# GpSimd gather loop: a fixed-length memset on a new SBUF tensor paces the indirect gathers

A Trainium2 kernel in raw Bass, reviewed for correctness before it was run.

## The reference

~~~python
import numpy as np
import jax
import jax.numpy as jnp
def _softmax(x, axis=-1):
    return jax.nn.softmax(x, axis=axis)
def _gelu(x):
    return jax.nn.gelu(x, approximate=True)
def _silu(x):
    return jax.nn.silu(x)
def _sigmoid(x):
    return jax.nn.sigmoid(x)
def _layernorm(x, axis=-1, eps=1e-05):
    m = jnp.mean(x, axis=axis, keepdims=True)
    v = jnp.var(x, axis=axis, keepdims=True)
    return (x - m) / jnp.sqrt(v + eps)
def _scatter_add(tgt, idx, src, axis=0):
    return tgt.at[idx].add(src)
def _segment_sum(src, seg, n):
    return jax.ops.segment_sum(src, seg, n)
kernel_name = 'mk_gnn_preln_d1_gnn_r8_93fdd7'
def setup_inputs(seed: int=0):
    np.random.seed(seed)
    _w = jnp.asarray
    def _rec_inputs():
        import jax
        import jax.numpy as jnp
        _gk = jax.random.key(seed)
        x = -0.000202 + 1 * jax.random.normal(jax.random.fold_in(_gk, 1), (6250, 128), jnp.float32)
        _s = jax.random.randint(jax.random.fold_in(_gk, 2), (100000,), 0, 6250, jnp.int32)
        _d = jax.random.randint(jax.random.fold_in(_gk, 3), (100000,), 0, 6250, jnp.int32)
        _loop = jnp.arange(6250, dtype=jnp.int32)
        src = jnp.concatenate([_s, _d, _loop])
        dst = jnp.concatenate([_d, _s, _loop])
        _o = jnp.argsort(dst, stable=True)
        src = src[_o]
        dst = dst[_o]
        edge_type_3 = jax.random.randint(jax.random.fold_in(_gk, 12), (206250,), 0, 3, jnp.int32)
        node_type_3 = jax.random.randint(jax.random.fold_in(_gk, 13), (6250,), 0, 3, jnp.int32)
        return (x, src, dst, edge_type_3, node_type_3)
    x, src, dst, edge_type_3, node_type_3 = _rec_inputs()
    def _L0_gnn_setup():
        import jax, jax.numpy as jnp
        import numpy as np
        N_NODES = 6250
        N_EDGES = 100000
        D = 128
        T = 3
        NODE_IN = D + T * D
        key = jax.random.key(seed)
        ks = jax.random.split(key, 8)
        scale = 0.05
        return {'node_feature': jax.random.normal(ks[0], (N_NODES, D), jnp.float32), 'W_e': jax.random.normal(ks[1], (T, D, D), jnp.float32) * scale, 'b_e': jnp.zeros((T, D), jnp.float32), 'W_n': jax.random.normal(ks[2], (T, D, NODE_IN), jnp.float32) * scale, 'b_n': jnp.zeros((T, D), jnp.float32), 'edge_src': jax.random.randint(ks[3], (N_EDGES,), 0, N_NODES, jnp.int32), 'edge_dst': jax.random.randint(ks[4], (N_EDGES,), 0, N_NODES, jnp.int32), 'edge_type': jax.random.randint(ks[5], (N_EDGES,), 0, T, jnp.int32), 'node_type': jax.random.randint(ks[6], (N_NODES,), 0, T, jnp.int32)}
    _L0_gnn_all = _L0_gnn_setup()
    _L0_gnn_in = {k: v for k, v in _L0_gnn_all.items() if k in ('W_e', 'b_e', 'W_n', 'b_n')}
    del _L0_gnn_all
    return {'x': x, 'src': src, 'dst': dst, 'edge_type_3': edge_type_3, 'node_type_3': node_type_3, 'L0_gnn_W_e': _L0_gnn_in['W_e'], 'L0_gnn_b_e': _L0_gnn_in['b_e'], 'L0_gnn_W_n': _L0_gnn_in['W_n'], 'L0_gnn_b_n': _L0_gnn_in['b_n']}
def reference(x, src, dst, edge_type_3, node_type_3, L0_gnn_W_e, L0_gnn_b_e, L0_gnn_W_n, L0_gnn_b_n):
    import jax
    import jax.numpy as jnp
    def _L0_gnn_ref(node_feature, W_e, b_e, W_n, b_n, edge_src, edge_dst, edge_type, node_type):
        import jax, jax.numpy as jnp
        import numpy as np
        N_NODES = 6250
        N_EDGES = 100000
        D = 128
        T = 3
        NODE_IN = D + T * D
        N, Din = node_feature.shape
        n_types = W_e.shape[0]
        out_dim = W_e.shape[1]
        src = node_feature[edge_src]
        parts = [jax.nn.relu(node_feature)]
        for t in range(n_types):
            msg = jax.nn.relu(src @ W_e[t].T + b_e[t])
            msg = jnp.where((edge_type == t)[:, None], msg, jnp.zeros((), msg.dtype))
            parts.append(jax.ops.segment_sum(msg, edge_dst, num_segments=N))
        agg = jnp.concatenate(parts, axis=1)
        updated = jnp.zeros((N, out_dim), node_feature.dtype)
        for t in range(n_types):
            o = agg @ W_n[t].T + b_n[t]
            updated = jnp.where((node_type == t)[:, None], o, updated)
        return updated + node_feature
    h = jnp.maximum(_layernorm(x, axis=-1), 0.0)
    x = x + _L0_gnn_ref(h, L0_gnn_W_e, L0_gnn_b_e, L0_gnn_W_n, L0_gnn_b_n, src, dst, edge_type_3, node_type_3)
    return x
_drawn_inputs = setup_inputs
def setup_inputs(seed=0):
    import zlib
    import numpy as np
    out = dict(_drawn_inputs(seed))
    spreads = {'L0_gnn_b_e': (0.0, 0.1), 'L0_gnn_b_n': (0.0, 0.1)}
    factors = {}
    for name, (base, spread) in spreads.items():
        noise = np.random.default_rng([zlib.crc32(name.encode()), seed]).standard_normal(out[name].shape)
        drawn = base * np.exp(spread * noise) if base else spread * noise
        out[name] = jnp.asarray(drawn.astype(out[name].dtype))
    for name, factor in factors.items():
        out[name] = (out[name] * factor).astype(out[name].dtype)
    return out
~~~

## The kernel before

This version passed the check below.

Parts that the change does not touch are left out, as marked.

~~~python
import concourse.bass as bass
from concourse import mybir
from contextlib import ExitStack
F32 = mybir.dt.float32
I32 = mybir.dt.int32
BF16 = mybir.dt.bfloat16
F16 = mybir.dt.float16
ALU = mybir.AluOpType
ACT = mybir.ActivationFunctionType
AX_X = mybir.AxisListType.X
P = 128
T = 3
EPS = 1e-5
TPG = 4
GE = TPG * P
UN = 4
HN = 8
MN = 8
CHUNKS = (8, 24)
XB = 4
DEVIATE = (6, 23)
FAR = 1 << 20
PAD_SRC = 2666666
PAD_TYPE = -T * PAD_SRC
BATCHES = 23
BW = 2
WT = 15
WE = WT * P
LEAD = 2
SLOTS = 6
OFF = (0, 3, 9, 11)
WID = (8, 8, 7, 9)
WS = 9
MID = 9
WG = 20
D_OFF = (0, 4, 9, 13, 17, 21, 25, 29, 33, 37, 40, 44, 48, 51, 55)
D_WID = (9, 9, 7, 7, 7, 7, 6, 6, 6, 7, 8, 7, 8, 9, 9)
D_WS = 9
D_MID = 27
D_AT = (0, 7, 12)
ROUND = 12582912.0
SL = 64
CUT = (0, 10, 20, 29, 39, 48, 56, 64)
UNITS = ((0, 1), (2, 3), (4, 5, 6))
OWN = ((0, 1, 2, 3), (5, 6, 7, 8), (10, 11, 12, 13, 14))
CROSS = (4, 9)
BG = BW * len(UNITS)
HALF = 64
LEFT = 32
HB = 49
HOTS = 3
WIDE = 8
WAKE = 10
MC = 7
SLOPE = 15.5
SLACK = 64
AHEAD = 72
def build(nc, x, src, dst, etype, ntype, w_e, b_e, w_n, b_n, out):
    N, D = x.shape
    E = src.shape[0]
    NB = -(-N // P)
    NF = N // P
    NR = N - NF * P
    NR16 = NR // 16 * 16
    G = -(-E // GE)
    GF = E // GE
    ER = E - GF * GE
    TD = T * D
    NW = BATCHES * BW
    E0 = E - NW * WE
    LR = LEAD + NW
    GD = -(-E0 // GE)
    NS = GD
    SF = E0 // GE
    SR = E0 - SF * GE
    PIECES = len(CUT) - 1
    NQ = T * BATCHES
    NA = LEFT + NB * P + SL
    NP = D // P + T
    SB_ = 2
    GB = SB_ + 1
    ES = SB_ * GE
    WC = (WT + 1) // 2
    EW = ES + WC * P
    JT = HB * D_WS
    COUNT = (P, GD - P)
    assert D == P and NR and ER and GF == G - 1 and NB == MC * 7 and NB == HB
    assert SF == GD - 1 and SR and LR <= HALF and LR % 16 == 0 and BW * SL <= 128 and max(D_WID) == D_WS and WT % 2 == 1
    assert HB * max(z - a for a, z in zip(CUT, CUT[1:])) <= 512 and CUT[-1] == SL
    assert 5 * EW <= T * NA and EW % 4 == 0 and OFF[-1] + WS == WG and D_OFF[-1] + D_WS == SL and T * JT < 2048
    assert LEFT >= D_MID and SLOPE * G * 1.0 <= N and P < GD <= 2 * P
    table = nc.dram_tensor("message_table", [NB * P, TD], F32, kind="Internal").ap()
    table_rows = table.rearrange("n (t d) -> (n t) d", t=T)
    kept_planes = nc.dram_tensor("kept_planes", [(T - 1) * MC, P, MC * 3 * D], BF16, kind="Internal").ap()
    own_hT = nc.dram_tensor("own_hT", [NB, D, P], F32, kind="Internal").ap()
    D0, D1 = 1, NS - 7
    def group_at(s):
        return NS - 1 - s
    DENSE = [("build", k) for k in range(BG)]
    for q in range(1, NQ):
        for k in range(BG):
            DENSE += [("build", q * BG + k), ("prod", (q - 1) * MC + k)]
        DENSE += [("prod", (q - 1) * MC + c) for c in range(BG, MC)]
    DENSE += [("prod", (NQ - 1) * MC + c) for c in range(MC)]
    EARLY = BG
    SIZE = {"prod": 3, "finish": 9}
    BUILD_SIZE = (2, 2, 3)
    def size(piece):
        kind, i = piece
        return BUILD_SIZE[i % 3] if kind == "build" else SIZE[kind]
    def dealt(finishing):
        steps = range(D0, D1 + 1)
        left = sum(size(piece) for piece in DENSE[EARLY:])
        share = (left + SIZE["finish"] * sum(finishing.count(s) for s in steps)) / len(steps)
        hand, at, room = {}, EARLY, 0.0
        for s in steps:
            room += share - SIZE["finish"] * finishing.count(s)
            z = at
            while z < len(DENSE) and (room >= size(DENSE[z]) / 2 or s == D1):
                room -= size(DENSE[z])
                z += 1
            hand[s], at = DENSE[at:z], z
        return hand
    def touches(g, i):
        return SLOPE * g - SLACK - MID <= (i + 1) * P - 1 and SLOPE * g + AHEAD + WG > i * P
    def wide_touches(w, i):
        first = SLOPE / TPG * (E0 // P + w * WT)
        return first - SLACK - D_MID <= (i + 1) * P - 1 and first + AHEAD + SL > i * P
    def plan(hand):
        at = {i: s for s in range(D0, D1 + 1) for kind, i in hand[s] if kind == "prod"}
        last = [at[q * MC + MC - 1] for q in range(NQ)]
        wide_done = [last[NQ - BATCHES + w // BW] + 2 for w in range(NW)]
        ready = [max([s for s in range(NS) if touches(group_at(s), i)] + [wide_done[w] for w in range(NW) if wide_touches(w, i)])
                 for i in range(NB)]
        order = sorted(range(NB), key=lambda i: (ready[i], i))
        fin = []
        for i in order:
            apart = 1 if fin and fin[-1] > last[NQ - 2] + 2 else 2
            after = 0 if ready[i] > D1 else 1
            fin.append(max(ready[i] + after, fin[-1] + apart if fin else 0))
        return at, last, ready, order, fin
    HAND = dealt([])
    for _ in range(6):
        HAND = dealt([f + 1 for f in plan(HAND)[4]])
    PROD_STEP, LAST, READY, ORDER, FIN = plan(HAND)
    def pieces(s):
        return HAND.get(s, [])
    LATE = [j for j in range(NB) if FIN[j] > LAST[NQ - 2] + 2]
    SECOND = LATE[1::2]
    def bank_last(j):
        return max([k for k in range(j) if (k in SECOND) == (j in SECOND)], default=None)
    STEPS = FIN[-1] + 3
    ADD_S, ADD_D, THROUGH = [], [], []
    n = 0
    for s in range(STEPS):
        for q in range(NQ):
            if LAST[q] + 2 == s:
                n += BW
                ADD_D.append(n)
        if s < NS:
            n += 1
            ADD_S.append(n)
        THROUGH.append(n)
    def sums_of(s):
        return [q for q in range(NQ) if LAST[q] + 1 == s]
    def turns_of(s):
        return [q for q in range(NQ) if LAST[q] + 1 == s]
    def adds_of(s):
        return [q for q in range(NQ) if LAST[q] + 2 == s]
    def fin_at(s):
        return [j for j in range(NB) if FIN[j] == s]
    SPLIT = (-1, -1, -1, 0, 0, 0, 2)
    def splits_at(s):
        return [m for m in range(MC) if SPLIT[m] == s]
    def kept_step(k):
        t, c = divmod(k, MC)
        a, z = (PROD_STEP[t * BATCHES * MC] if t else SPLIT[-1]) + 5, PROD_STEP[((t + 1) * BATCHES - 2) * MC]
        return a + (z - 6 - a) * c // (MC - 1)
    KEEP = [kept_step(k) for k in range((T - 1) * MC)]
    FETCH = [PROD_STEP[((k // MC + 1) * BATCHES - 1) * MC + k % MC] for k in range((T - 1) * MC)]
    def keeps_at(s):
        return [k for k in range((T - 1) * MC) if KEEP[k] == s]
    def fetches_at(s):
        return [k for k in range((T - 1) * MC) if FETCH[k] == s]
    with ExitStack() as ctx:
        def sb(name, shape, dt=F32):
            return ctx.enter_context(nc.sbuf_tensor(name, shape, dt))
        def sem(name):
            return ctx.enter_context(nc.semaphore(name))
        acc = sb("acc", [P, T, NA])
        nodes = acc[:, :, LEFT:LEFT + NB * P]
        flat = acc[:, :, :].rearrange("p t n -> p (t n)")
        mem = sb("mem", [P, NB * 3 * D // 2])
        planes = mem[:, :].bitcast(BF16).rearrange("p (h v d) -> p h v d", h=NB, v=3)
        rows = sb("rows", [P, SLOTS, TPG, D])
        def prep(a, k):
            return a[:, k * EW:(k + 1) * EW]
        def near(a):
            return a[:, 0:ES].rearrange("p (b j) -> p b j", b=SB_)
        def far(a):
            return a[:, ES:EW]
        e_src, e_dst, e_typ = (prep(flat, k).bitcast(I32) for k in range(3))
        e_rel = prep(flat, 3).bitcast(I32)
        e_ok = prep(flat, 4)
        e_idx = rows[:, 0:SB_, :, :].rearrange("p s u d -> p s (u d)")
        e_key = prep(mem, 0)
        FW = EW - ES
        e_jlo = mem[:, EW:EW + 2 * FW].rearrange("p (a j) -> p a j", a=2)
        e_hi = mem[:, EW + 2 * FW:EW + 3 * FW].bitcast(I32)
        spare = mem[:, EW + 3 * FW:]
        AB = HB * BW * SL
        KEPT = [u for own in OWN for u in own]
        JW = HB * sum(D_WID[u] for u in KEPT)
        JAT = {u: HB * sum(D_WID[v] for v in KEPT if v < u) for u in KEPT}
        JB = max(AB, NB * D)
        arena = sb("arena", [P, JB + -(-JW // 2)])
        counts = [arena[:, a * AB // 2:(a + 1) * AB // 2].bitcast(F16).rearrange("p (h c) -> p h c", h=HB)
                  for a in range(2)]
        jhot = arena[:, JB:].bitcast(BF16)
        xb = arena[:, 0:NB * D]
        wn_raw = arena[:, NB * D:NB * D + T * NP * D].rearrange("p (t i) -> p t i", t=T)
        lhot = sb("lhot", [P, len(KEPT), P], BF16)
        jmid = {u: sb(f"jmid{u}", [P, 2, HB * D_WID[u]], BF16) for u in CROSS}
        lmid = {u: sb(f"lmid{u}", [P, 2, P], BF16) for u in CROSS}
        onehot = sb("onehot", [P, 4, TPG, T * WS])
        iota_c = sb("iota_c", [P, 1])
        iota_j = sb("iota_j", [P, HB * D_WS], F16)
        iota_l = sb("iota_l", [P, P], F16)
        ident = sb("ident", [P, P])
        lo = sb("lo", [P, GB])
        mid = sb("mid", [P, GB])
        bound = sb("bound", [P, GB])
        all_ok = sb("all_ok", [P, 1])
        row_ok = sb("row_ok", [P, GB])
        rest_row = sb("rest_row", [1, 1])
        idx = sb("idx", [P, NS, TPG], I32)
        key = sb("key", [P, GD, TPG], F16)
        jkey = sb("jkey", [P, NW, 2 * WC])
        lkey = sb("lkey", [P, NW, 2 * WC])
        col_s = sb("col_s", [1, -(-GD // 4) * 4], I32)
        col_d = sb("col_d", [1, BATCHES, 4], I32)
        flag = sb("flag", [1, 4], I32)
        we_raw = spare[:, 0:TD].rearrange("p (t i) -> p t i", t=T)
        bias = [spare[0:3, (1 + k) * TD:(2 + k) * TD] for k in range(2)]
        bias_p = spare[0:3, 3 * TD:5 * TD].rearrange("t (k o) -> t k o", k=2)
        bias_h = spare[0:3, 5 * TD:6 * TD].bitcast(BF16).rearrange("t (k o) -> t k o", k=2)
        nt_raw = spare[:, 7 * TD:7 * TD + P].bitcast(I32)
        nt_f = spare[:, 7 * TD + P:7 * TD + 2 * P]
        iota_p = spare[:, 7 * TD + 2 * P:7 * TD + 3 * P]
        e_aux = spare[:, 7 * TD + 3 * P:7 * TD + 6 * P].bitcast(I32).rearrange("p (a j) -> p a j", a=3)
        consts_at = 7 * TD + 6 * P
        off_v = spare[:, consts_at:consts_at + WC]
        wid_v = spare[:, consts_at + WC:consts_at + 2 * WC]
        upper = spare[:, consts_at + 2 * WC:consts_at + 2 * WC + 1]
        firsts = spare[:, consts_at + 2 * WC + 1:consts_at + 2 * WC + 4]
        weT = sb("weT", [P, TD])
        wnT = sb("wnT", [P, NP, TD])
        be_all = sb("be_all", [P, TD], BF16)
        bn_all = sb("bn_all", [P, TD], BF16)
        ones = sb("ones", [P, P], BF16)
        pick = sb("pick", [3, 2])
        ntT = sb("ntT", [P, NB])
        mask = sb("mask", [P, T, NB])
        stats = sb("stats", [P, 4, 6])
        mv = sb("mv", [P, NB, 2])
        std = sb("std", [P, NB])
        rstd = sb("rstd", [P, NB])
        nbias = sb("nbias", [P, NB])
        eps = sb("eps", [P, 1])
        zero = sb("zero", [P, 1])
        warm = sb("warm", [P, 1])
        work = sb("work", [P, 3 * MC * D + 4 * D])
        msg = work[:, 0:4 * TD].rearrange("p (s t) -> p s t", s=4)
        more = rows[:, SB_:SLOTS, :, :].rearrange("p s u d -> p (s u d)")
        def msg_at(i):
            s = i % MN
            return msg[:, s, :] if s < UN else more[:, (s - UN) * TD:(s - UN + 1) * TD]
        h = work[:, 4 * TD:4 * TD + 4 * D].rearrange("p (s d) -> p s d", s=4)
        hT = work[:, 4 * TD + 4 * D:4 * TD + 12 * D].rearrange("p (s d) -> p s d", s=HN)
        st = [work[:, a * MC * D:(a + 1) * MC * D].rearrange("p (h d) -> p h d", h=MC) for a in range(3)]
        raw = st[0]
        made = work[:, MC * D:MC * D + MC * 3 * D // 2].bitcast(BF16).rearrange("p (h v d) -> p h v d", h=MC, v=3)
        hT_own = work[:, 3 * MC * D:3 * MC * D + 4 * D].rearrange("p (s d) -> p s d", s=4)
        fb_h_own = work[:, 0:D]
        fb_hT_own = work[:, D:2 * D]
        xr = sb("xr", [P, 4, D])
        slots = sb("slots", [BW * SL, 2, D])
        ps = [ctx.enter_context(nc.psum_tensor(f"ps{i}", [P, 512], F32)) for i in range(8)]
        psT = ps[0:2]
        psH = [ps[2], ps[3], ps[6], ps[7]]
        psE = ps[4:6]
        psS = ps[0]
        psI = ps[1]
        psB = ps[2:5]
        psQ = ps[5:7]
        psF = ps[7]
        def sums_bank(j):
            return psQ[(NQ - 2) % 2] if j in SECOND else psF
        edges_in = sem("edges_in")
        x_in = [sem(f"x_in{i}") for i in range(3)]
        we_in = sem("we_in")
        wn_in = sem("wn_in")
        bias_in = sem("bias_in")
        small_in = sem("small_in")
        zeroed = sem("zeroed")
        consts = sem("consts")
        windows = sem("windows")
        lead_ok = sem("lead_ok")
        ident_ok = sem("ident_ok")
        types_ok = sem("types_ok")
        bias_ok = sem("bias_ok")
        pads = sem("pads")
        xpad = sem("xpad")
        dv = sem("dv")
        w_t = sem("w_t")
        w_c = sem("w_c")
        stat = sem("stat")
        var_ok = sem("var_ok")
        std_ok = sem("std_ok")
        norm_ok = sem("norm_ok")
        idx_ok = sem("idx_ok")
        key_ok = sem("key_ok")
        jkey_ok = sem("jkey_ok")
        low_ok = sem("low_ok")
        turn_t = sem("turn_t")
        turn_a = sem("turn_a")
        turn_d = sem("turn_d")
        ok_all = sem("ok_all")
        edge_done = sem("edge_done")
        ctl_ok = sem("ctl_ok")
        acc_zero = sem("acc_zero")
        h_ok = sem("h_ok")
        h_t = sem("h_t")
        hT_ok = sem("hT_ok")
        tab_mm = sem("tab_mm")
        tab_msg = [sem(f"tab_msg{i}") for i in range(UN)]
        tab_out = [sem(f"tab_out{i}") for i in range(MN)]
        landed = [sem(f"landed{i}") for i in range(SLOTS)]
        hot_ok = sem("hot_ok")
        grp_mm = sem("grp_mm")
        acc_add = sem("acc_add")
        m_in = [sem(f"m_in{i}") for i in range(3)]
        m_top = sem("m_top")
        m_rest = sem("m_rest")
        m_mid = sem("m_mid")
        m_low = sem("m_low")
        k_in = sem("k_in")
        k_top = sem("k_top")
        k_rest = sem("k_rest")
        k_mid = sem("k_mid")
        k_low = sem("k_low")
        k_out = sem("k_out")
        plane_in = [sem(f"plane_in{c}") for c in range(MC)]
        dhot_ok = sem("dhot_ok")
        d_build = sem("d_build")
        d_count = sem("d_count")
        d_prod = sem("d_prod")
        d_sum = sem("d_sum")
        d_turn = sem("d_turn")
        x_ld = [sem(f"x_ld{i}") for i in range(4)]
        o_st = [sem(f"o_st{i}") for i in range(4)]
        hT_out = [sem(f"hT_out{i}") for i in range(HN)]
        hT_ld = [sem(f"hT_ld{i}") for i in range(4)]
        fin_mm = sem("fin_mm")
        fin_part = sem("fin_part")
        fin_ok = sem("fin_ok")
        fb_free = sem("fb_free")
        fb_in = sem("fb_in")
        fb_go = sem("fb_go")
        fb_land = sem("fb_land")
        fb_hot = sem("fb_hot")
        fb_mm = sem("fb_mm")
        fb_add = sem("fb_add")
        fb_iota = sem("fb_iota")
        fb_zero = sem("fb_zero")
        fb_x = sem("fb_x")
        fb_h = sem("fb_h")
        fb_t = sem("fb_t")
        fb_hT = sem("fb_hT")
        fb_fin = sem("fb_fin")
        fb_part = sem("fb_part")
        fb_row = sem("fb_row")
        fb_out = sem("fb_out")
        fb_iw = arena[:, 0:TD]
        fb_one = arena[:, TD:TD + TPG * TD].rearrange("p (u w) -> p u w", u=TPG)
        fb_key = [arena[:, 5 * TD + k * TPG:5 * TD + (k + 1) * TPG] for k in range(2)]
        fb_raw = arena[:, 5 * TD + 4 * TPG:5 * TD + 7 * TPG].bitcast(I32).rearrange("p (a u) -> p a u", a=3)
        fb_idx = arena[:, 5 * TD + 3 * TPG:5 * TD + 4 * TPG].bitcast(I32)
        fb_stage = arena[:, 6 * TD:7 * TD].rearrange("p (t d) -> p t d", t=T)
        ROWS_OUT = [16 * len(range(s, NB, MN)) for s in range(MN)]
        SETS = "AAAAAADDDADADDA"
        IDX, LOW, KEY, PAIR, OK, TYP = 4, 6, 7, 9, 13, 14
        TURN_AT = (22, 24, 26, 28, 30, 32, 34, 36, 41, 42, 44, 45, 46)
        SHARED = 35
        ZEROES = -(-(T * NA - 5 * EW) // GE)
        EDGE_LOADS = 3 * 6 + 4
        G16 = (SF - P) // 16 * 16
        CUTS = (0,) + CHUNKS + (NB,)
        X_PARTS = -(-(NF - CHUNKS[1]) // XB)
        def blk(i):
            return slice(i * D, (i + 1) * D)
        def act_has(i):
            return i % 2 == 0 or i < SHARED
        def wide_keys(to, m):
            n = 2 * TPG
            b = (m - PAIR) // 2
            return (to[:, :, b * n:(b + 1) * n].rearrange("p w (c h) -> p c h w", h=2),
                    psE[m % 2][:, :].rearrange("p (c h w) -> p c h w", h=2, w=HALF)[:, :, :, LEAD:LR])
        def bank_of(i, p):
            return i // 3 * PIECES + p
        def set_sem(m):
            e = SETS[m]
            return turn_a if e == "A" else turn_d, SETS[:m + 1].count(e)
# ... lines 414 to 444 left out
                more_groups(*a)
                dense_rows(*a)
            for h in range(2):
                at = slice(h * HALF, h * HALF + LR)
                sp.dma_start(e_aux[at, 0:2, :], dense_tiles(dst)[:, D_AT[0]:D_AT[1] + 1:D_AT[1] - D_AT[0], :]).then_inc(edges_in, 16)
                sp.dma_start(e_aux[at, 2, :], dense_tiles(dst)[:, D_AT[2], :]).then_inc(edges_in, 16)
            for a in arrays:
                last_groups(*a)
            for i in range(NB):
                sp.wait_ge(hT_ok, i + 1)
                sp.dma_start(own_hT[i, :, :], hT[:, i % HN, :]).then_inc(hT_out[i % HN], 16)
                sp.wait_ge(tab_msg[i % UN], i // UN + 1)
                sp.dma_start(table[i * P:(i + 1) * P, :], msg_at(i)).then_inc(tab_out[i % MN], 16)
                if i < X_PARTS:
                    a = CHUNKS[1] + i * XB
                    load_x_rows(a, min(a + XB, NF), 2)
                if i == X_PARTS:
                    sp.wait_ge(xpad, 1)
                    sp.dma_start(xb[0:NR16, NF * D:NB * D], x[NF * P:NF * P + NR16, :]).then_inc(x_in[2], 16)
                    sp.dma_start(xb[NR16:NR, NF * D:NB * D], x[NF * P + NR16:N, :]).then_inc(x_in[2], 16)
                if i == X_PARTS + 2:
                    sp.dma_start(wn_raw[:, :, :], w_n.rearrange("t o i -> o t i")).then_inc(wn_in, 16)
            for s in range(HN):
                sp.wait_ge(hT_out[s], 16 * len(range(s, NB, HN)))
            for s in range(MN):
                sp.wait_ge(tab_out[s], ROWS_OUT[s])
            def load_planes(m):
                if m >= 3:
                    sp.wait_ge(m_low, m - 2)
                sp.dma_start(st[m % 3][:, :, :], table[m * MC * P:(m + 1) * MC * P, 0:D]
                             .rearrange("(h p) d -> p h d", p=P)).then_inc(m_in[m % 3], 16)
            def load_raw(k):
                t, c = k // MC + 1, k % MC
                if k == 0:
                    sp.wait_ge(m_low, MC)
                else:
                    sp.wait_ge(k_low, k)
                sp.dma_start(raw[:, :, :], table[c * MC * P:(c + 1) * MC * P, t * D:(t + 1) * D]
                             .rearrange("(h p) d -> p h d", p=P)).then_inc(k_in, 16)
            def keep(k):
                sp.wait_ge(k_low, k + 1)
                sp.dma_start(kept_planes[k, :, :], made.rearrange("p h v d -> p (h v d)")).then_inc(k_out, 16)
            def fetch(k):
                t, c = k // MC + 1, k % MC
                sp.wait_ge(k_out, 16 * (k + 1))
                sp.wait_ge(d_prod, (t * BATCHES - 1) * MC + c + 1)
                sp.dma_start(planes[:, c * MC:(c + 1) * MC, :, :].rearrange("p h v d -> p (h v d)"),
                             kept_planes[k, :, :]).then_inc(plane_in[c], 16)
            def load_x(j):
                i = ORDER[j]
                if j >= 4:
                    sp.wait_ge(o_st[j % 4], 16 * (j // 4))
                n = min(P, N - i * P)
                sp.dma_start(xr[0:n, j % 4, :], x[i * P:i * P + n, :]).then_inc(x_ld[j % 4], 16)
                sp.dma_start(hT_own[:, j % 4, :], own_hT[i, :, :]).then_inc(hT_ld[j % 4], 16)
            def store(j):
                i = ORDER[j]
                sp.wait_ge(fin_ok, j + 1)
                n = min(P, N - i * P)
                sp.dma_start(out[i * P:i * P + n, :], xr[0:n, j % 4, :]).then_inc(o_st[j % 4], 16)
            for m in splits_at(-1):
                load_planes(m)
            for j in range(3):
                load_x(j)
            for m in splits_at(0):
                load_planes(m)
            for s in range(STEPS):
                for m in splits_at(s + 1):
                    load_planes(m)
                for k in keeps_at(s + 1):
                    load_raw(k)
                for k in keeps_at(s - 2):
                    keep(k)
                for j in fin_at(s - 2):
                    store(j)
                    if j + 3 < NB:
                        load_x(j + 3)
                for k in fetches_at(s):
                    fetch(k)
            for a in range(4):
                sp.wait_ge(o_st[a], 16 * len(range(a, NB, 4)))
        @block.gpsimd
        def _(pool):
            pool.iota(iota_p, [[1, P]], base=0, channel_multiplier=0,
                      allow_small_or_imprecise_dtypes=True).then_inc(consts, 1)
            pool.iota(iota_c[:, :], [[0, 1]], base=0, channel_multiplier=1,
                      allow_small_or_imprecise_dtypes=True).then_inc(consts, 1)
            pool.memset(xb[:, NF * D:NB * D], 0.0).then_inc(xpad, 1)
            pool.memset(e_src[:, GE:EW], PAD_SRC).then_inc(pads, 1)
            pool.memset(e_typ[:, GE:EW], PAD_TYPE).then_inc(pads, 1)
            pool.memset(e_aux, FAR)
            pool.memset(e_dst[:, GE:EW], FAR).then_inc(pads, 1)
            pool.iota(bound[:, 0:SB_], [[4 * P, SB_]], base=0, channel_multiplier=4,
                      allow_small_or_imprecise_dtypes=True).then_inc(consts, 1)
            pool.iota(bound[:, SB_:GB], [[0, 1]], base=E0 // P - LEAD * WT, channel_multiplier=WT,
                      allow_small_or_imprecise_dtypes=True).then_inc(consts, 1)
            pool.iota(iota_j[:, :], [[1, HB * D_WS]], base=1, channel_multiplier=0,
                      allow_small_or_imprecise_dtypes=True).then_inc(consts, 1)
            pool.iota(iota_l[:, :], [[1, P]], base=1, channel_multiplier=0,
                      allow_small_or_imprecise_dtypes=True).then_inc(consts, 1)
            pool.wait_ge(consts, 6)
            pool.wait_ge(edges_in, 16 * EDGE_LOADS)
            for h in range(2):
                pool.memset(far(e_typ)[h * HALF:h * HALF + LEAD, :], PAD_TYPE).then_inc(lead_ok, 1)
                pool.wait_ge(lead_ok, h + 1)
            for k in range(ZEROES):
                pool.wait_ge(h_ok, CHUNKS[0] + k + 1)
                a = 5 * EW + k * GE
                pool.memset(flat[:, a:min(a + GE, T * NA)], 0.0).then_inc(acc_zero, 1)
            for done, array in enumerate((1, 0, 3, 2, 4)):
                pool.wait_ge(edge_done, done + 1)
                for k in range(4):
                    a = array * EW + k * EW // 4
                    pool.memset(flat[:, a:a + EW // 4], 0.0).then_inc(acc_zero, 1)
            pool.wait_ge(turn_a, IDX + SB_)
            for s in range(MN):
                pool.wait_ge(tab_out[s], ROWS_OUT[s])
            for s in range(NS):
                if s >= SLOTS:
                    pool.wait_ge(grp_mm, s - (SLOTS - 1))
                for u in range(TPG):
                    pool.indirect_dma_start(
                        out=rows[:, s % SLOTS, u, :], out_offset=None, in_=table_rows,
                        in_offset=bass.IndirectOffsetOnAxis(ap=idx[:, group_at(s), u:u + 1], axis=0),
                    ).then_inc(landed[s % SLOTS], 16)
            pool.wait_ge(ctl_ok, 1)
            rest = pool.value_load(flag[0:1, 0:1], min_val=0, max_val=1)
            with pool.If(rest > 0):
                pool.wait_ge(d_prod, NQ * MC)
                pool.wait_ge(grp_mm, NS)
                pool.wait_ge(d_build, NQ * BW * PIECES)
                pool.iota(fb_iw, [[1, TD]], base=1, channel_multiplier=0,
                          allow_small_or_imprecise_dtypes=True).then_inc(fb_iota, 1)
                turns = pool.alloc_register("turns")
                pool.reg_mov(turns, 1)
                with pool.Fori(0, G) as r:
                    pool.wait_ge(fb_go, pool.snap(turns, min_val=1))
                    pool.reg_add(turns, turns, 1)
                    for u in range(TPG):
                        pool.indirect_dma_start(
                            out=rows[:, 0, u, :], out_offset=None, in_=table_rows,
                            in_offset=bass.IndirectOffsetOnAxis(ap=fb_idx[:, u:u + 1], axis=0),
                        ).then_inc(fb_land, 16)
        @block.tensor
        def _(pe):
            n = [0]
            def weight(a):
                if n[0] >= 2:
                    pe.wait_ge(w_c, n[0] - 1)
                pe.transpose(psT[n[0] % 2][:, 0:P], a, ident[:, :]).then_inc(w_t, 1)
                n[0] += 1
            pe.wait_ge(consts, 6)
            for k in range(WAKE):
                pe.matmul(psE[k % 2][:, 0:HB * WIDE], iota_l[:, :], iota_j[:, 0:HB * WIDE], start=True, stop=True)
            pe.wait_ge(ident_ok, 1)
            pe.wait_ge(we_in, 16)
            for t in range(T):
                weight(we_raw[:, t, :])
            def tr(i):
                pe.wait_ge(h_ok, i + 1)
                pe.transpose(psT[i % 2][:, 0:P], h[:, i % UN, :], ident[:, :]).then_inc(h_t, 1)
            def mm(i):
                s = i % UN
                if i >= UN:
                    pe.wait_ge(tab_msg[s], i // UN)
                if i == 0:
                    pe.wait_ge(hT_ok, 1)
                    pe.matmul(psH[s][:, 0:TD], hT[:, i % HN, :], weT[:, :], start=True, stop=False)
                    pe.wait_ge(bias_ok, 1)
                    pe.matmul(psH[s][:, 0:TD], ones[:, :], be_all[:, :], start=False, stop=True).then_inc(tab_mm, 1)
                    return
                pe.matmul(psH[s][:, 0:TD], ones[:, :], be_all[:, :], start=True, stop=False)
                pe.wait_ge(hT_ok, i + 1)
                pe.matmul(psH[s][:, 0:TD], hT[:, i % HN, :], weT[:, :], start=False, stop=True).then_inc(tab_mm, 1)
            def turn(m, n, cols):
                if m >= 2:
                    pe.wait_ge(*set_sem(m - 2))
                for u in range(n):
                    t = pe.transpose(psE[m % 2][:, u * P:(u + 1) * P], cols(u), ident[:, :])
                t.then_inc(turn_t, 1)
            def row(m, n, col):
                pe.wait_ge(*set_sem(m - 2))
                for b in range(n):
                    t = pe.matmul(psE[m % 2][0:1, b * P:(b + 1) * P], col(b), ident[:, :], start=True, stop=True)
                t.then_inc(turn_t, 1)
            def part(u):
                return slice(u * P, (u + 1) * P)
            pe.wait_ge(w_c, n[0])
            tr(0)
            for i in range(NB):
                if i + 1 < NB:
                    tr(i + 1)
                mm(i)
                if i in TURN_AT:
                    m = TURN_AT.index(i)
                    if m < IDX:
                        if m == 0:
                            pe.wait_ge(wn_in, 16)
                        turn(m, T, lambda t: wn_raw[:, t, m * D:(m + 1) * D])
                    elif m < LOW:
                        if m == IDX:
                            pe.wait_ge(idx_ok, 1)
                        turn(m, TPG, lambda u: e_idx[:, m - IDX, part(u)])
                    elif m < KEY:
                        pe.wait_ge(low_ok, 1)
                        row(m, GB, lambda b: lo[:, b:b + 1])
                    elif m < PAIR:
                        if m == KEY:
                            pe.wait_ge(key_ok, 1)
                        turn(m, TPG, lambda u: near(e_key)[:, m - KEY, part(u)])
                    else:
                        if m == PAIR:
                            pe.wait_ge(jkey_ok, 1)
                        b, a = divmod(m - PAIR, 2)
                        turn(m, TPG, lambda u: e_jlo[:, a, part(TPG * b + u)])
            pe.wait_ge(ok_all, 1)
            row(OK, 1, lambda b: all_ok[:, 0:1])
            pe.wait_ge(types_ok, 1)
            turn(TYP, 1, lambda t: nt_f)
            for k in range(UN):
                pe.wait_ge(tab_msg[k], len(range(k, NB, UN)))
            pe.wait_ge(*set_sem(OK))
            pe.wait_ge(*set_sem(TYP))
            def gathered(s):
                pe.wait_ge(landed[s % SLOTS], 16 * TPG * (s // SLOTS + 1))
                pe.wait_ge(hot_ok, s + 1)
                if s >= 1:
                    pe.wait_ge(acc_add, ADD_S[s - 1])
                to = psS[:, 0:T * WG].rearrange("p (t w) -> p t w", t=T)
                for u in range(TPG):
                    m = pe.matmul(to[:, :, OFF[u]:OFF[u] + WS], rows[:, s % SLOTS, u, :],
                                  onehot[:, s % 4, u, :].rearrange("p (t w) -> p t w", t=T),
                                  start=(u == 0), stop=(u == TPG - 1), skip_group_check=True)
                m.then_inc(grp_mm, 1)
            def hots(i, u):
                if u in CROSS:
                    return lmid[u][:, i // 3 % 2, :], jmid[u][:, i // 3 % 2, :]
                return lhot[:, KEPT.index(u), :], jhot[:, JAT[u]:JAT[u] + HB * D_WID[u]]
            def count(i):
                pe.wait_ge(dhot_ok, i + 1)
                for p in UNITS[i % 3]:
                    m = bank_of(i, p)
                    if m >= 3:
                        pe.wait_ge(d_count, m - 2)
                    low, high = CUT[p], CUT[p + 1]
                    tiles = [u for u in range(WT) if D_OFF[u] < high and D_OFF[u] + D_WID[u] > low]
                    for u in tiles:
                        a, z = max(D_OFF[u], low), min(D_OFF[u] + D_WID[u], high)
                        rows_hot, cols_hot = hots(i, u)
                        t = pe.matmul(psB[m % 3][:, HB * (a - low):HB * (z - low)], rows_hot,
                                      cols_hot[:, HB * (a - D_OFF[u]):HB * (z - D_OFF[u])],
# ... lines 696 to 1281 left out
_INS = ["x", "src", "dst", "edge_type_3", "node_type_3", "L0_gnn_W_e", "L0_gnn_b_e", "L0_gnn_W_n", "L0_gnn_b_n"]
def kernel(**inputs):
# ... lines 1284 to 1289 left out
    for name in _INS:
        a = _np.ascontiguousarray(inputs[name])
        arrays[f"in_{name}_dram"] = a
        args.append(nc.dram_tensor(f"in_{name}_dram", a.shape, _mybir.dt.from_np(a.dtype), kind="ExternalInput").ap())
    shape = _np.shape(inputs["x"])
    out = nc.dram_tensor("out_dram", shape, _mybir.dt.float32, kind="ExternalOutput").ap()
# ... lines 1296 to 1299 left out
~~~

## The change

The GpSimd queue issues four indirect row gathers per edge group. The change spaces them out, so that they do not flood the DMA engines and crowd the other traffic of the main loop. After each gather GpSimd fills a private SBUF tensor, `idle`, of `PACE` = 192 fp32 columns with zeros. Nothing reads that tensor, so the memset acts as a delay of fixed length, and the semaphores and the data flow stay as they were.

~~~diff
--- before.py
+++ after.py
@@ -54,8 +54,9 @@
 MC = 7
 SLOPE = 15.5
 SLACK = 64
 AHEAD = 72
+PACE = 192
 def build(nc, x, src, dst, etype, ntype, w_e, b_e, w_n, b_n, out):
     N, D = x.shape
     E = src.shape[0]
     NB = -(-N // P)
@@ -284,8 +285,9 @@
         fb_h_own = work[:, 0:D]
         fb_hT_own = work[:, D:2 * D]
         xr = sb("xr", [P, 4, D])
         slots = sb("slots", [BW * SL, 2, D])
+        idle = sb("idle", [P, PACE])
         ps = [ctx.enter_context(nc.psum_tensor(f"ps{i}", [P, 512], F32)) for i in range(8)]
         psT = ps[0:2]
         psH = [ps[2], ps[3], ps[6], ps[7]]
         psE = ps[4:6]
@@ -566,8 +568,9 @@
                     pool.indirect_dma_start(
                         out=rows[:, s % SLOTS, u, :], out_offset=None, in_=table_rows,
                         in_offset=bass.IndirectOffsetOnAxis(ap=idx[:, group_at(s), u:u + 1], axis=0),
                     ).then_inc(landed[s % SLOTS], 16)
+                    pool.memset(idle[:, :], 0.0)
             pool.wait_ge(ctl_ok, 1)
             rest = pool.value_load(flag[0:1, 0:1], min_val=0, max_val=1)
             with pool.If(rest > 0):
                 pool.wait_ge(d_prod, NQ * MC)
~~~

## The check

The check is the build for the chip, then a run in the instruction-level simulator with its race detector on. The run must end, and the outputs must be finite and agree with the reference within bounds. The ways it can end:

A. it passes
B. a data race: two accesses to the same memory (SBUF, PSUM or DRAM) that nothing orders, a PSUM bank conflict among them
C. a semaphore race: a wait that different increments can meet, or an increment or clear that is not ordered with a wait and can change what the wait sees
D. deadlock or hang: instructions wait on each other for ever, whether the build finds the cycle, the simulator stops, or the run times out
E. NaN or inf turns up in an output or on the way
F. wrong values: finite, but they differ from the reference by more than the check allows
G. a read of memory that was never written or still holds another tile's data, or an access out of bounds
H. the build refuses the kernel: no space, an operand or instruction that the hardware rules do not allow, or a check of the builder such as low-precision accumulation
I. the chip stops the program with an error

## The review, before the run

**What changes.** There is one new allocation, `idle = sb("idle", [P, PACE])`, and one new instruction, `pool.memset(idle[:, :], 0.0)`, inside the `u` loop. With E = 206250, E0 = 206250 − 46·1920 = 117930, so GD = NS = 231. The memset therefore runs 231·4 = 924 times.

**SBUF space (the place of least trust).** The bytes per partition are:
- `acc` 76416, `mem` 37632, `rows` 12288, `arena` (6272 + 2401)·4 = 34692.
- `work` 12800, `wnT` 6144, `idx` 3696, `lhot` 3328, `jkey` and `lkey` 5888, `jmid` 2744, `xr` 2048.
- The rest, from `key`, `onehot` and `weT` down to the scalars, is about 13.9 KB.

The old total is about 211530 bytes. If each tensor is rounded up to 32 bytes, about 534 bytes of padding bring it to 212064. The Trainium skill's SBUF page gives 224 KiB active less 16 KiB of descriptor scratch, which is 212992 bytes. `idle` needs 192·4 = 768 bytes, so the new total is 212832 and at most 160 bytes remain. A few small builder constants would still fit. A 64-byte rounding would not, but it would leave the old kernel at most 192 bytes. A width of 256 columns would already overflow, so 192 looks fitted to the space left. It is tight, and it fits under the likely rounding.

**Race on `idle`.** GpSimd is the only writer and there is no reader, view or alias: `idle` is its own `sb` tensor, not a slice of `mem`, `arena` or `work`. The only overlapping pairs are consecutive memsets on one engine, a write after a write of the same bytes with the same value.

The Trainium skill's GPSIMD page limits the same-engine danger to an instruction that reads partitions another core wrote. Here every core rewrites its own 16 partitions and nothing reads.

The accepted version already relies on GpSimd program order. `pool.memset(e_aux, FAR)` carries no increment, although DMAs later write `e_aux`; the only visible cover is a later increment such as `pads`. On TensorE, the `WAKE` matmuls rewrite `psE[k % 2]` without waits. A detector that demanded a semaphore for same-engine writes would reject the new line, and that risk remains.

**Gather slots.** The guard `pool.wait_ge(grp_mm, s - (SLOTS - 1))` still precedes the four gathers of group s. It proves that group s − 6, the last user of that slot, has been consumed. The memset comes after each issue and touches neither `rows` nor `idx`.

**Semaphore counts.** `landed[s % SLOTS]` still rises 4·16 = 64 per group, matching `16 * TPG * (s // SLOTS + 1)` in `gathered`. The new memset increments nothing, so no total or threshold moves.

**Deadlock.** The memset waits on nothing. GpSimd reaches `pool.wait_ge(ctl_ok, 1)` later but in the same order. TensorE waits on `landed` as before. The DVE port shared with GpSimd can only delay a memset. Adding 924 short fills does not threaten the run's end.

**Fallback branch.** `pool.If(rest > 0)` and its `Fori` are untouched. They reuse `rows` and `arena`, neither of which overlaps `idle`.

**Legality.** An fp32 memset of [128, 192] in SBUF is the same instruction form as the existing `acc_zero` fills. No PSUM operand is involved.

**Uninitialised reads and numerics.** Nothing reads `idle`. No arithmetic, index or dtype changes, so the results are those of the accepted version.

**Ordering that leaned on timing.** Slower gathers only make `landed` later, and every visible consumer waits on it. The table drain, `pool.wait_ge(tab_out[s], ROWS_OUT[s])`, still stands before the first gather.

Chances: A 0.70, B 0.13, C 0.01, D 0.02, E 0.005, F 0.01, G 0.01, H 0.11, I 0.005.

Forecast: A

## The result

The version failed with a data race.

~~~text
RaceCondition: Single-core race (core 0)
WRITE(idle) without proper synchronization with prior op WRITE(idle) which is Pool instruction #58, but this WRITE is only synchronized with Pool instructions through #18.
Prior Instruction I-745 :  PL Memset out=[dt.float32@idle_set:[[192, 128], [1, 192]]] mode=Const constant=0 
Current Instruction I-749 :  PL Memset out=[dt.float32@idle_set:[[192, 128], [1, 192]]] mode=Const constant=0 
~~~

## The repair

A later version passed the same check. Against the failing version:

~~~diff
--- before.py
+++ after.py
@@ -49,19 +49,18 @@
 LEFT = 32
 HB = 49
 HOTS = 3
 WIDE = 8
 WAKE = 10
 MC = 7
 SLOPE = 15.5
 SLACK = 64
 AHEAD = 72
-PACE = 192
 def build(nc, x, src, dst, etype, ntype, w_e, b_e, w_n, b_n, out):
     N, D = x.shape
     E = src.shape[0]
     NB = -(-N // P)
     NF = N // P
     NR = N - NF * P
     NR16 = NR // 16 * 16
     G = -(-E // GE)
     GF = E // GE
@@ -280,19 +279,18 @@
         hT = work[:, 4 * TD + 4 * D:4 * TD + 12 * D].rearrange("p (s d) -> p s d", s=HN)
         st = [work[:, a * MC * D:(a + 1) * MC * D].rearrange("p (h d) -> p h d", h=MC) for a in range(3)]
         raw = st[0]
         made = work[:, MC * D:MC * D + MC * 3 * D // 2].bitcast(BF16).rearrange("p (h v d) -> p h v d", h=MC, v=3)
         hT_own = work[:, 3 * MC * D:3 * MC * D + 4 * D].rearrange("p (s d) -> p s d", s=4)
         fb_h_own = work[:, 0:D]
         fb_hT_own = work[:, D:2 * D]
         xr = sb("xr", [P, 4, D])
         slots = sb("slots", [BW * SL, 2, D])
-        idle = sb("idle", [P, PACE])
         ps = [ctx.enter_context(nc.psum_tensor(f"ps{i}", [P, 512], F32)) for i in range(8)]
         psT = ps[0:2]
         psH = [ps[2], ps[3], ps[6], ps[7]]
         psE = ps[4:6]
         psS = ps[0]
         psI = ps[1]
         psB = ps[2:5]
         psQ = ps[5:7]
         psF = ps[7]
@@ -331,18 +329,19 @@
         edge_done = sem("edge_done")
         ctl_ok = sem("ctl_ok")
         acc_zero = sem("acc_zero")
         h_ok = sem("h_ok")
         h_t = sem("h_t")
         hT_ok = sem("hT_ok")
         tab_mm = sem("tab_mm")
         tab_msg = [sem(f"tab_msg{i}") for i in range(UN)]
         tab_out = [sem(f"tab_out{i}") for i in range(MN)]
+        paced = sem("paced")
         landed = [sem(f"landed{i}") for i in range(SLOTS)]
         hot_ok = sem("hot_ok")
         grp_mm = sem("grp_mm")
         acc_add = sem("acc_add")
         m_in = [sem(f"m_in{i}") for i in range(3)]
         m_top = sem("m_top")
         m_rest = sem("m_rest")
         m_mid = sem("m_mid")
         m_low = sem("m_low")
@@ -559,23 +558,25 @@
                     a = array * EW + k * EW // 4
                     pool.memset(flat[:, a:a + EW // 4], 0.0).then_inc(acc_zero, 1)
             pool.wait_ge(turn_a, IDX + SB_)
             for s in range(MN):
                 pool.wait_ge(tab_out[s], ROWS_OUT[s])
             for s in range(NS):
                 if s >= SLOTS:
                     pool.wait_ge(grp_mm, s - (SLOTS - 1))
                 for u in range(TPG):
+                    if s or u:
+                        pool.memset(std[:, :], 0.0).then_inc(paced, 1)
+                        pool.wait_ge(paced, s * TPG + u)
                     pool.indirect_dma_start(
                         out=rows[:, s % SLOTS, u, :], out_offset=None, in_=table_rows,
                         in_offset=bass.IndirectOffsetOnAxis(ap=idx[:, group_at(s), u:u + 1], axis=0),
                     ).then_inc(landed[s % SLOTS], 16)
-                    pool.memset(idle[:, :], 0.0)
             pool.wait_ge(ctl_ok, 1)
             rest = pool.value_load(flag[0:1, 0:1], min_val=0, max_val=1)
             with pool.If(rest > 0):
                 pool.wait_ge(d_prod, NQ * MC)
                 pool.wait_ge(grp_mm, NS)
                 pool.wait_ge(d_build, NQ * BW * PIECES)
                 pool.iota(fb_iw, [[1, TD]], base=1, channel_multiplier=0,
                           allow_small_or_imprecise_dtypes=True).then_inc(fb_iota, 1)
                 turns = pool.alloc_register("turns")
~~~

## Which parts matter

Each of these was run through the same check:

- only the part of the repair at lines 340 to 340 (from `landed = [sem(f"landed{i}") for i in range(SLOTS)]`) of the failing version: failed with a data race, as before
- only the part of the repair at lines 572 to 572 (from `pool.memset(idle[:, :], 0.0)`) of the failing version: passed the check

## Why

**The fault.** The failing version adds a line inside the `u` loop:

`pool.memset(idle[:, :], 0.0)`

Every trip writes the whole of `idle`. The tool prints the same output pattern for both instructions, `[[192, 128], [1, 192]]`, which is 128 partitions by 192 columns. The memset has no `.then_inc`, so it reports its completion on no semaphore of its own, and between one memset and the next GpSimd waits for nothing that would show it.

**Order of events.** Take s = 0, u = 0 and then u = 1. GpSimd issues a gather, a memset of `idle`, a second gather and a second memset of `idle`. No wait stands between the two memsets. The only wait in the loop, `pool.wait_ge(grp_mm, s - (SLOTS - 1))`, starts at s = 6, so the first 6·4 = 24 memsets have no wait anywhere among them. From s = 6 on, that wait concerns TensorE's use of `rows`, not the memsets.

The checker therefore sees two writes of the same bytes by one engine and asks what proves that the first is complete. Its answer is that the second is "only synchronized with Pool instructions through #18", while the first is "Pool instruction #58". Issue order on GpSimd did not count as proof.

The message fits the code before the loop. The last wait there on GpSimd's own increments is `pool.wait_ge(lead_ok, h + 1)`, early in the block. The later ones (`h_ok`, `edge_done`, `turn_a`, `tab_out`) report other engines' work or DMAs. How the tool numbers instructions is not shown, so #18 and #58 cannot be pinned to lines, nor I-745 and I-749 to particular trips.

**What removes it.** Deleting the one memset, the part at line 572, passed the check on its own. That removes the racing writes, and the delay with them.

The declaration `paced = sem("paced")` alone failed with the same race, as it must: with nothing else changed, nothing increments that semaphore or waits on it.

The full repair keeps the pacing in an ordered form:

`pool.memset(std[:, :], 0.0).then_inc(paced, 1)`
`pool.wait_ge(paced, s * TPG + u)`

The guard `if s or u` skips only the first trip, so the memset of trip (s, u) is number s·4 + u, exactly the value waited for. The last is 230·4 + 3 = 923. Each memset is thus proved complete before the next gather, and so before the next memset. This is a cure by real ordering, not a way of hiding the conflict from the checker. The added memset and wait without the rest of the repair were not run.

**What has nothing to do with the race.** Deleting `PACE` and the `idle` allocation is tidying, since the version without line 572 passed with both still in place. The move from `idle` to `std` and the shorter fill (NB = 49 columns instead of 192) change space and delay. Keeping `idle` and adding the increment and the wait should also satisfy the checker; not run.

**Not settled.** What orders the new write of `std` after its earlier readers lies in lines left out; the whole repair passed. Nothing shows whether either form of pacing changed any timing.

## On a chip

Probably only the checker objects: every memset writes the same zeros, nothing reads `idle`, and the Trainium skill's GPSIMD page says each core works on its own 16 partitions. This is inferred from the code and that page; no chip run is shown.

## The review in hindsight

The review found the exact pair, "consecutive memsets on one engine, a write after a write of the same bytes", and wrote that a detector demanding a semaphore for same-engine writes "would reject the new line". It named the cause, gave B 0.13 and chose A.

The step that went wrong is "The accepted version already relies on GpSimd program order." Neither example stretches to this pair. `pool.memset(e_aux, FAR)` is followed by DMAs from another queue, and a later GpSimd increment such as `pads` can cover it, as the review itself noted. It is not one GpSimd instruction rewriting another's bytes. The `WAKE` matmuls run on TensorE and say nothing about how GpSimd is treated.

The visible GpSimd code pointed the other way. `pool.wait_ge(consts, 6)` and `pool.wait_ge(lead_ok, h + 1)` make GpSimd wait on its own increments, which would be hard to explain if issue order sufficed.

The review also argued from harmlessness: identical values, no reader, each core on its own partitions. That answers what a chip would do. The check asked whether anything orders the two writes, and no line did.

The conclusion that `idle` fits in SBUF held: the build accepted the allocation. The slot and semaphore counts were not contradicted.

## What to carry to other kernels

When a change puts a compute instruction off TensorE in a loop that writes the same tensor on every trip, look for a completion increment on it or on a later compute instruction of that engine and a wait before the next write, or an explicit drain, even if one engine does all the writing and nobody reads the tensor. Issue order on GpSimd did not count for this race detector. An accepted precedent for program order must be the same engine rewriting the same bytes with no semaphore path and no drain or barrier between. To keep such a filler, give it `.then_inc` and wait for its ordinal, checking that ordinal at the first and last trips, and, if the filler borrows a tensor, checking what orders it against that tensor's other readers and writers.
